# A change to a kernel

A Trainium2 kernel in raw Bass. Each change is traced through the code before it is run; then its result is given, and at the end why.

## The inputs

From the reference program:

~~~python
kernel_name = 'mk_macaron_d2_jaxref_r4_a1a2ec'
~~~

The reference program's inputs, by name, type and shape:

~~~text
L0_attn_x: float32 [8, 512, 256]
L0_attn_Wv: float32 [256, 256]
L0_attn_Wk: float32 [256, 256]
L0_attn_bk: float32 [256]
L0_attn_Wq: float32 [256, 256]
L0_attn_bq: float32 [256]
L0_attn_Wo: float32 [256, 256]
L0_ffn_w_gate: float32 [704, 256]
L0_ffn_w_up: float32 [704, 256]
L0_ffn_w_down: float32 [256, 704]
L1_attn_wq: float32 [256, 256]
L1_attn_aq: float32 [16, 256]
L1_attn_bq: float32 [256, 16]
L1_attn_wk: float32 [256, 256]
L1_attn_ak: float32 [16, 256]
L1_attn_bk: float32 [256, 16]
L1_attn_wv: float32 [256, 256]
L1_attn_av: float32 [16, 256]
L1_attn_bv: float32 [256, 16]
L1_attn_wo: float32 [256, 256]
L1_attn_ao: float32 [16, 256]
L1_attn_bo: float32 [256, 16]
L1_ffn_gamma_x: float32 [256]
L1_ffn_gamma_slot: float32 [256]
L1_ffn_slot_embeds: float32 [8, 128, 256]
L1_ffn_w1: float32 [256, 1024]
L1_ffn_w2: float32 [1024, 256]
~~~

## The kernel

This version passes the check below. Parts that the changes do not touch are left out, as marked.

~~~python
from contextlib import ExitStack
import numpy as np
import concourse.bass as bass
from concourse import mybir
B, T, D, P = 8, 512, 256, 128
NT = T // P
F, FC = 704, 6
FH = F // 2
NS, HID = 1024, 1024
NH, HD = 16, 16
VN = 2 * HD + 1
GROUP = (4, 2, 1, 1)
# ... lines 13 to 24 stand in the diff
PACE = {"f0": 45.0, "a0": 46.0, "a1": 110.0, "f1": 110.0}
LAST = {"f0": 62.0, "a0": 45.0, "a1": 145.0, "f1": 150.0}
# ... lines 27 to 47 left out
def at_a0(b):
    return AT["a0", b]
# ... lines 50 to 73 left out
W_SPLIT = {k: i + 1 for i, k in enumerate(("q", "k", "v", "o", "w1", "w2"))}
# ... lines 75 to 77 left out
def shape_constants():
# ... lines 79 to 88 stand in the diff
    for h in range(2):
# ... lines 90 to 100 left out
    def wait_ge(self, name, value):
        if value <= 0:
            return
        if self.notes is not None:
            self.notes.append(("wait", name, value))
        elif self.seen.get(name, 0) < value:
            self.eng.wait_ge(self.sems[name], value)
            self.seen[name] = value
    def tick(self):
        self.own += 1
        return self.own
# ... lines 112 to 119 left out
    def after(self, i, name, value):
        if self.q.notes is not None:
            self.q.notes.append(("after", i, name, value))
        self.free[i] = (name, value)
# ... lines 124 to 129 left out
    def then_inc(self, sem, by=1):
        self.notes[-1][3:5] = [self.names[id(sem)], by]
# ... lines 132 to 144 left out
    def activation(self, out, src, func, scale=1.0, bias=0.0, accum_out=None):
        plain = func in (mybir.ActivationFunctionType.Copy, mybir.ActivationFunctionType.Relu)
        return self.note((150 if accum_out is None else 330) + self.each(out, 0.853), None if plain else func)
    def tensor_copy(self, out, src):
        return self.vec(out, 0.75)
    def tensor_tensor(self, out, l, r, op):
        return self.note(630) if op == mybir.AluOpType.pow else self.vec(out)
    def tensor_scalar(self, out, *args):
        return self.note(150 + self.each(out, 3.75)) if self.kind == "pool" else self.vec(out, 0.55)
    def scalar_tensor_tensor(self, out, *args):
        return self.vec(out)
# ... lines 156 to 165 left out
    def dma_start(self, out, src, **kw):
        return self.note(60)
# ... lines 168 to 279 left out
def chain(stage, n):
    for i in range(n):
        yield from stage(i)
def bc(ap, n):
    return ap.unsqueeze(len(ap.shape)).broadcast_to(list(ap.shape) + [n])
# ... lines 285 to 291 stand in the diff
        def sb(name, shape, dt, st=ctx):
# ... lines 293 to 306 stand in the diff
                "a1_s2", "a1_ex", "a1_ph", "a1_pl", "a1_av", "a1_ri", "a1_c0", "a1_ca", "a1_c", "a1_cT", "a1_ch",
# ... lines 308 to 313 left out
        cst = sb("cst", [P, C_ALL], f32)
# ... lines 315 to 320 stand in the diff
        w1a = {n: [sb(f"a1w{n}{m}", [P, 2, D], f16) for m in "hl"] for n in "qkvo"}
        se = [sb(f"f1se{n}", [P, 2, NS], f16) for n in "hl"]
        w1 = [sb(f"f1w1{n}", [P, 2, HID], f16) for n in "hl"]
        w2 = [sb(f"f1w2{n}", [P, 8, D], f16) for n in "hl"]
        ln = {}
# ... lines 326 to 335 left out
        stA, stB, stC, stD = ExitStack(), ExitStack(), ExitStack(), ExitStack()
        a1 = {"xh": sb("a1xh", [P, 2, D], f32, stC), "xT": sb("a1xT", [P, 2, 2, T], f16, stC), "st": sb("a1st", [P, 2, 2, T], f16, stC),
              "Q": sb("a1Q", [P, 8, T], f16, stC), "K": sb("a1K", [P, 8, T], f16, stC), "V": sb("a1V", [P, 2, NT, NH, VN], f16, stC),
              "PT": sb("a1PT", [P, 2, 2, T], f32, stC), "pr": sb("a1pr", [P, 2, 2, 2, T], f16, stC),
              "nm": sb("a1nm", [P, 2, 8, NT], f32, stC),
              "mh": sb("a1mh", [P, 8, NT], f16, stC), "mt": sb("a1mt", [P, 2, 2, 4 * NT], f32, stC), "mr": sb("a1mr", [64, 2, P], f16, stC),
              "ri": sb("a1ri", [P, 2, 8], f32, stC), "c": sb("a1c", [P, 2, P], f32, stC), "cT": sb("a1cT", [P, 2, 2, T], f16, stC)}
# ... lines 343 to 345 left out
        f0 = {"xh": sb("f0xh", [P, 2, D], f32, stA), "Yx": sb("f0Yx", [P, 2 * D], f32, stA), "Mx": sb("f0Mx", [P, 2 * D], f32, stA),
              "scx": sb("f0scx", [P, 2, 2 * D // 16], f32, stA), "xT": sb("f0xT", [P, 2, 2, 2, 2 * P], f16, stA),
              "h": sb("f0h", [P, 3, F], f32, stA), "Y": sb("f0Y", [P, 2, FC * P], f32, stA), "M": sb("f0M", [P, 2, F], f32, stA),
              "sc": sb("f0sc", [P, 2, 2, F // 16], f32, stA), "hT": sb("f0hT", [P, 2, 2, FC * P], f16, stA),
              "gap": sb("f0gap", [P, 704], f32, stA)}
        w0 = {n: [sb(f"a0w{n}{m}", [P, 2, D], f16, stB) for m in "hl"] for n in "qkvo"}
# ... lines 352 to 358 stand in the diff
        wide = sb("wraw", [P, 4096], f32, stB)
# ... lines 360 to 367 left out
        xn = sb("f1xn", [P, NT, D], f32, stD)
# ... lines 369 to 379 left out
        wY = f0["h"][:, :, :].rearrange("p i n -> p (i n)")
        wM = f0["Y"][:, :, :].rearrange("p i n -> p (i n)")
# ... lines 382 to 385 left out
        gslot = wst[:, 256:512]
# ... lines 387 to 389 left out
        psum = ctx.enter_context(nc.psum_tensor("psum", [P, 8, 512], f32))
# ... lines 391 to 417 left out
        def sync(e, q, banks):
# ... lines 419 to 427 left out
            def weights():
# ... lines 429 to 441 left out
                for i, nm in enumerate(("L0_attn_bq", "L0_attn_bk")):
                    e.dma_start(bias0[:, i, :], a[nm].rearrange("(k p) -> p k", p=P),
# ... lines 444 to 453 stand in the diff
                e.dma_start(raw_se.rearrange("p (j d) -> p j d", d=D),
                            a["L1_ffn_slot_embeds"].rearrange("e t d -> (e t) d").rearrange("(j p) d -> p j d", p=P)).then_inc(s["w_dma2"], 16)
# ... lines 456 to 487 left out
        def tensor(e, q, banks):
# ... lines 489 to 491 left out
            def three(out, lh, ll, rh, rl, start, stop):
                e.matmul(out, lh, rh, start=start, stop=False)
                e.matmul(out, lh, rl, start=False, stop=False)
                return e.matmul(out, ll, rh, start=False, stop=stop)
# ... lines 496 to 636 left out
            def a0_blocks(b):
                S = at_a0(b)
                xT, kf, kT, qT = a0["xT"], a0["kf"], a0["kT"], a0["qT"]
                for n in range(NT):
# ... lines 641 to 650 left out
                    if n < NT - 1:
# ... lines 652 to 654 left out
                            ins = tr(v[:, D + c * P:D + (c + 1) * P], kf[:, c, ns])
# ... lines 656 to 662 stand in the diff
# ... lines 663 to 665 left out
                    ins.then_inc(s["a0_a"])
                    banks.after(5, "a0_af", i + 1)
# ... lines 668 to 681 stand in the diff
                    ins.then_inc(s["a0_y"])
                    banks.after(6, "a0_yl", i + 1)
                    if n < NT - 1:
                        yield N + 6.2
                        q.wait_ge("a0_nl", 3 * b + n + 1)
                        kn = a0["kn"][:, n % 2, :, :]
# ... lines 688 to 694 stand in the diff
                S = at_a0(b)
# ... lines 696 to 746 left out
            def a1_first(b):
                S = at_a1(b)
                for c in range(2):
                    for g, (t, j0, n) in enumerate(A1_GROUPS):
# ... lines 751 to 754 left out
                        W = (t + 1) * P
# ... lines 756 to 775 left out
            def a1_second(b):
                S = at_a1(b)
                for c in range(2):
                    for g, (t, j0, n) in enumerate(A1_GROUPS):
                        yield S + a1_s2_at(c, g)
                        q.wait_ge(f"a1_m{c}", 64 * (b + 1))
                        W = (t + 1) * P
# ... lines 783 to 795 left out
            def a1_values(b):
                S = at_a1(b)
                for c in range(2):
                    for g, (t, j0, n) in enumerate(A1_GROUPS):
# ... lines 800 to 805 left out
                        W = (t + 1) * P
                        slot = ((2 * b + c) * NG + g) % 2
                        for i in range(n):
                            for odd in range(2):
                                h = 2 * (j0 + i) + odd
                                for kb in range(t + 1):
                                    for m in range(2):
                                        ins = e.matmul(cv[:, h, :], a1["pr"][:, slot, m, odd, i * W + kb * P:i * W + (kb + 1) * P],
# ... lines 814 to 820 stand in the diff
# ... lines 821 to 837 left out
            def f1_front(j):
# ... lines 839 to 845 stand in the diff
                        ins = tr(v[:, t * P:(t + 1) * P], xn[:, t, k * P:(k + 1) * P])
# ... lines 847 to 979 left out
            return [weights(),
                  *[chain(z, 2 * B) for z in (f0_tokens, f0_gate, f0_down)],
# ... lines 982 to 995 stand in the diff
                    q.wait_ge("w_T", g + 1)
# ... lines 997 to 999 left out
                    else:
                        src, dst = halves(key, psum[:, g % 8, :])
                        e.activation(dst[0], src, ACT.Copy, scale=1.0 if key[0] == "se" else WS).then_inc(s["w_h"])
# ... lines 1003 to 1019 stand in the diff
                        q.wait_ge("f0_u", 4 * (f - 1) + 2 * tp + 2)
                    e.activation(f0["xT"][:, tp, 0, :, :], psum[:, 0, :].rearrange("p (k n) -> p k n", k=2), ACT.Copy, scale=XS).then_inc(s["f0_xh"])
            def f0_hidden(f):
                S = at_f0(f)
                for t in range(NT):
# ... lines 1025 to 1028 left out
                    q.wait_ge("f0_g", ft + 1)
                    if ft >= 3:
# ... lines 1031 to 1040 stand in the diff
                    ft = 4 * f + t
                    G = S + 10.0 + 10.0 * t
                    for p in range(2):
# ... lines 1044 to 1049 left out
                        e.activation(f0["hT"][:, t % 2, 0, cs], src, ACT.Copy, scale=HS)
# ... lines 1051 to 1056 stand in the diff
                    e.activation(a0["xT"][:, 0, k, :], psum[:, 4 + k, :], ACT.Copy).then_inc(s["a0_xh"])
# ... lines 1058 to 1064 stand in the diff
            def a0_qk(b):
                S = at_a0(b)
                for g in range(4):
# ... lines 1068 to 1075 stand in the diff
                        e.activation(a0["kT"][:, 0, c, :], a0["kf"][:, c, :], ACT.Copy, scale=QS).then_inc(s["a0_kh"])
            def a0_blocks(b):
                S = at_a0(b)
                for n in range(NT):
                    N = S + 12.0 + 7.0 * n
                    i = 4 * b + n
# ... lines 1082 to 1104 stand in the diff
                                 scale=YS / (AS * VS)).then_inc(s["a0_yh"])
                    if n < NT - 1:
                        yield N + 7.9
                        q.wait_ge("a0_S", 3 * b + n + 1)
                        e.activation(a0["Sr"][:, m, 0, :, :], a0["S"][:, :, :], ACT.Copy, scale=SS / (QS * VS)).then_inc(s["a0_Sh"])
# ... lines 1110 to 1115 stand in the diff
                                 ACT.Copy).then_inc(s["a1_xh"])
# ... lines 1117 to 1164 left out
            def f1_front(j):
                S = at_f1(j)
                for k in range(2):
                    yield S + 7.3 + 1.0 * k
# ... lines 1169 to 1175 stand in the diff
                    t, hf = divmod(n, 2)
# ... lines 1177 to 1252 left out
        def vector(e, q, banks):
            def weights():
# ... lines 1255 to 1257 left out
                e.tensor_copy(idb[:, :], cst[:, C_ID:C_ID + P]).then_inc(s["w_k"])
                for i, (key, w) in enumerate((("gate", 1280), ("up", 1280), ("tail", 512), ("down", 1408))):
# ... lines 1260 to 1266 left out
                    e.tensor_scalar(sc_, sc_, 1.0 / 6.0, 1e-12, ALU.mult, ALU.max).then_inc(s["dve"])
# ... lines 1268 to 1281 stand in the diff
                        yield 6.0
                    q.wait_ge("w_q", i + 1)
            def weight_halves():
                for g, key in enumerate(W_GROUPS):
# ... lines 1286 to 1295 left out
                    if key == ("down", 3):
                        q.wait_ge("w_l", W_L[key])
                        e.memset(wd[0][0:64, FC - 1, :], 0.0).then_inc(s["w_k"])
                        e.memset(wd[1][0:64, FC - 1, :], 0.0).then_inc(s["w_k"])
# ... lines 1300 to 1311 stand in the diff
                    e.bn_stats(wst[:, 8 * j:8 * j + 6], raw_se[:, j * D:(j + 1) * D]).then_inc(s["dve"])
# ... lines 1313 to 1321 left out
                e.tensor_tensor(mn[:, :], mn[:, :], m8[:, :, 1], ALU.add).then_inc(s["w_sq"])
# ... lines 1323 to 1332 left out
                    e.scalar_tensor_tensor(sj, sj, mn[:, j:j + 1], gslot, ALU.mult, ALU.mult).then_inc(s["w_se"])
            def normalize(c, b, up_to):
# ... lines 1335 to 1340 left out
                for t in range(NT):
# ... lines 1342 to 1351 stand in the diff
                yield S
                if f < B:
# ... lines 1354 to 1372 stand in the diff
                    e.tensor_scalar(c_, c_, 1.0 / 6.0, 1e-12, ALU.mult, ALU.max).then_inc(s["dve"])
# ... lines 1374 to 1387 stand in the diff
                    e.scalar_tensor_tensor(xT[:, 1, :, :], psum[:, 0, :].rearrange("p (k n) -> p k n", k=2), XS, xT[:, 0, :, :],
                                           ALU.mult, ALU.subtract).then_inc(s["f0_xl"])
            def f0_hidden(f):
                S = at_f0(f)
                for t in range(NT):
# ... lines 1393 to 1401 left out
                    e.scalar_tensor_tensor(h3, psum[:, 2:4, 0:FH], 1.0 / (XS * WS), h3, ALU.mult, ALU.mult).then_inc(s["f0_th"])
# ... lines 1403 to 1409 left out
                    e.tensor_scalar(c_, c_, 1.0 / 6.0, 1e-12, ALU.mult, ALU.max).then_inc(s["dve"])
# ... lines 1411 to 1428 stand in the diff
                    ft = 4 * f + t
# ... lines 1430 to 1432 left out
                    e.scalar_tensor_tensor(x, psum[:, 2, 0:D], 0.5 / (HS * WS), x, ALU.mult, ALU.add).then_inc(s["f0_xu"])
            def a0_front(b):
# ... lines 1435 to 1460 stand in the diff
                    e.scalar_tensor_tensor(a0["kT"][:, 1, c, :], a0["kf"][:, c, :], QS, a0["kT"][:, 0, c, :],
                                           ALU.mult, ALU.subtract).then_inc(s["a0_kl"])
            def a0_blocks(b):
                S = at_a0(b)
                for n in range(NT):
# ... lines 1466 to 1481 stand in the diff
                    e.scalar_tensor_tensor(yT[:, 1, :, qrows(n)], psum[:, 6, 0:D].rearrange("p (c t) -> p c t", c=2), YS / (AS * VS),
# ... lines 1483 to 1496 left out
            def a0_update(b):
                S = at_a0(b)
                for t in range(NT):
# ... lines 1500 to 1506 stand in the diff
                e.memset(a1["K"][32:64, :, :], MAXROW).then_inc(s["a1_on"])
# ... lines 1508 to 1511 left out
            def a1_front(b):
# ... lines 1513 to 1526 stand in the diff
                    e.tensor_tensor(a1["xT"][:, 1, :, ts], psum[:, 2, :].rearrange("p (k n) -> p k n", k=2), a1["xT"][:, 0, :, ts],
# ... lines 1528 to 1532 left out
                    e.scalar_tensor_tensor(a1["st"][:, i % 2, 1, :], psum[:, 2, :], (0.25, 1.0)[k] / WS,
                                           a1["st"][:, i % 2, 0, :], ALU.mult, ALU.subtract).then_inc(s["a1_sl"])
# ... lines 1535 to 1572 left out
            def a1_ctx(b):
                S = at_a1(b)
                cT = a1["cT"]
                for c in range(2):
                    for t in range(NT):
                        n = 8 * b + 4 * c + t
# ... lines 1579 to 1592 stand in the diff
                        if c == 1:
# ... lines 1594 to 1597 left out
            def f1_front(j):
# ... lines 1599 to 1626 left out
                if j == 0:
# ... lines 1628 to 1638 stand in the diff
                    e.tensor_tensor(f1xT[:, 1, k, :], psum[:, 4 + k, :], f1xT[:, 0, k, :], ALU.subtract).then_inc(s["f1_xl"])
# ... lines 1640 to 1739 left out
        def gpsimd(e, q, banks):
            def powers(c, up_to, done, n, rms=False):
# ... lines 1742 to 1744 left out
# ... lines 1745 to 1751 stand in the diff
            def a0_powers(b):
# ... lines 1753 to 1763 left out
                e.tensor_tensor(wst[:, 120:128], mn[:, :], wst[:, 112:120], ALU.pow).then_inc(s["w_pw"])
# ... lines 1765 to 1770 left out
                    e.tensor_tensor(blocks16(v), blocks16(f0["Yx"][:, :]), bc(f0["scx"][:, 0, :], 16), ALU.mult).then_inc(s["f0_xq"])
# ... lines 1772 to 1780 left out
            def f0_halves(f):
                S = at_f0(f)
                for t in range(NT):
                    ft = 4 * f + t
                    G = S + 10.0 + 10.0 * t
                    for p in range(2):
                        cs = slice(4 * P * p, 4 * P * p + (4 * P, 2 * P)[p])
                        yield G + 16.5 + 1.2 * p
# ... lines 1789 to 1805 stand in the diff
# ... lines 1806 to 1815 left out
            def f1_mlp(j):
                S = at_f1(j)
                for c in range(4):
                    for hp in range(4):
                        yield S + 50.0 + 20.0 * c + 1.6 * hp + 3.2
                        q.wait_ge("f1_hh", 16 * j + 4 * c + hp + 1)
# ... lines 1822 to 1828 stand in the diff
# ... lines 1829 to 1857 left out
~~~

## The check

Each version is built for the chip and then run in the instruction-level simulator with its race detector on. The run must end, and the outputs must be finite and agree with the reference within bounds. A version can fail by a data race, a semaphore race, a deadlock, NaN or inf, wrong values, a read of memory that it has not written, or a refusal by the build. The simulator fills memory that was never written with NaN and refuses most reads of bytes that still belong to an earlier tile.

## Change 1, to the kernel above

~~~diff
--- before.py
+++ after.py
@@ -13,12 +13,12 @@
 DECAY = 0.99
 MAXROW = 4096.0
 WS, XS, HS = 64.0, 64.0, 16.0
-QS, AS, VS, SS, YS = 1024.0, 64.0, 256.0, 16.0, 16.0
+QS, AS, VS, SS, YS = 1024.0, 16.0, 256.0, 4.0, 4.0
 SLS, VA = 16.0, 16.0
 BETA = DECAY ** P
-C_ID, C_ROW, C_MASK, C_VB, C_MAG, C_BF = 0, 128, 256, 384, 385, 386
+C_ID, C_MASK, C_KB, C_OUT, C_BF = 0, 128, 256, 257, 258
 C_ALL = C_BF + 288
-MAGIC = 1.5 * 2.0 ** 22
+MAGIC = 2.0 ** 23 / 1.9
 TIE = 1.0 - 2.0 ** -22
 FULL = slice(0, T)
 T0 = 55.0
@@ -79,10 +79,9 @@
     i = np.arange(P, dtype=np.float64)
     c = np.zeros((P, C_ALL), np.float64)
     c[:, C_ID:C_ID + P] = np.eye(P)
-    c[:, C_ROW:C_ROW + P] = QS * DECAY ** i[None, :]
     c[:, C_MASK:C_MASK + P] = np.where(i[:, None] <= i[None, :], AS / (QS * QS) * DECAY ** (-i[:, None]), 0.0)
-    c[:, C_VB] = DECAY * DECAY ** (P - 1 - i)
-    c[:, C_MAG] = -MAGIC
+    c[:, C_KB] = QS * DECAY * DECAY ** (P - 1 - i)
+    c[:, C_OUT] = DECAY ** i / (YS * WS)
     c = c.astype(np.float32)
     neg = np.where(i[None, :] <= i[:, None], 0.0, -1e30).astype(np.float32)
     m = np.zeros((P, 2, 2, P), np.float32)
@@ -285,7 +284,7 @@
 def blocks16(ap):
     return ap.rearrange("p (n k) -> p n k", k=16)
 def build(nc, a):
-    f32, bf16, f16, u32 = mybir.dt.float32, mybir.dt.bfloat16, mybir.dt.float16, mybir.dt.uint32
+    f32, bf16, f16 = mybir.dt.float32, mybir.dt.bfloat16, mybir.dt.float16
     ALU, ACT, AX = mybir.AluOpType, mybir.ActivationFunctionType, mybir.AxisListType.X
     ctx = ExitStack()
     with ctx:
@@ -293,14 +292,14 @@
             return st.enter_context(nc.sbuf_tensor(name, shape, dt))
         s = {}
         for name in (
-                "dve", "w_dma", "w_dma2", "w_dma3", "w_qm", "w_qr", "w_q", "w_sq", "w_pw", "w_se", "w_T", "w_h", "w_l", "w_b",
-                "w_sh", "w_sl", "w_k",
+                "dve", "w_dma", "w_dma2", "w_dma3", "w_qy", "w_qr", "w_q", "w_sq", "w_pw", "w_se", "w_T", "w_h", "w_l", "w_b",
+                "w_sh", "w_sl", "w_k", "w_g",
                 "xin0", "xin1", "xin2", "xin3", "out",
                 "ln_ve", "ln_rs", "a0_ve", "a0_rs",
-                "f0_xm", "f0_xr", "f0_xy", "f0_xq", "f0_xT", "f0_xh", "f0_xl", "f0_g", "f0_u", "f0_si", "f0_th",
+                "f0_xn", "f0_xm", "f0_xr", "f0_xy", "f0_xq", "f0_xT", "f0_xh", "f0_xl", "f0_g", "f0_u", "f0_si", "f0_th",
                 "f0_hm", "f0_hr", "f0_hy", "f0_hq", "f0_hT", "f0_hY", "f0_hl", "f0_dn", "f0_xu",
-                "a0_xn", "a0_xT", "a0_xh", "a0_xl", "a0_pj", "a0_sg", "a0_qr", "a0_qh", "a0_ql", "a0_kh", "a0_kl",
-                "a0_v", "a0_kt", "a0_a", "a0_vf", "a0_vb", "a0_vh", "a0_vl", "a0_nh", "a0_nl", "a0_af", "a0_ah",
+                "a0_xn", "a0_xT", "a0_xh", "a0_xl", "a0_pj", "a0_sg", "a0_qh", "a0_ql", "a0_kh", "a0_kl",
+                "a0_v", "a0_kt", "a0_a", "a0_vh", "a0_vl", "a0_nh", "a0_nl", "a0_af",
                 "a0_al", "a0_y", "a0_yh", "a0_yl", "a0_kv", "a0_S", "a0_Sh", "a0_Sl", "a0_o", "a0_xu",
                 "a1_xn", "a1_xT", "a1_xh", "a1_xl", "a1_pj", "a1_sh", "a1_sl", "a1_q0", "a1_q1", "a1_k0", "a1_k1",
                 "a1_on", "a1_v", "a1_vh", "a1_vl", "a1_s1", "a1_m", "a1_mt", "a1_mT", "a1_mr", "a1_m0", "a1_m1",
@@ -315,6 +314,7 @@
         idb = sb("idb", [P, P], bf16)
         pw = sb("pw", [P, 8], f32)
         gx = sb("gx", [P, D], f32)
+        g1 = sb("g1", [P, 2], f32)
         xb = sb("x", [P, B, NT, D], f32)
         ident = cst[:, C_ID:C_ID + P]
         neg = cst[:, C_BF:C_ALL].bitcast(bf16)
@@ -352,7 +352,7 @@
         bias0 = sb("a0b", [P, 2, 2], f32, stB)
         a0 = {"xh": sb("a0xh", [P, NT, D], f32, stB), "xT": sb("a0xT", [P, 2, 2, T], f16, stB), "qT": sb("a0qT", [P, 2, 2, T], f16, stB),
               "kf": sb("a0kf", [P, 2, T], f32, stB), "kT": sb("a0kT", [P, 2, 2, T], f16, stB), "qf": sb("a0qf", [P, 2, T], f32, stB),
-              "kn": sb("a0kn", [P, 2, 2, D], f16, stB), "vf": sb("a0vf", [P, 2, 2, D], f32, stB), "v": sb("a0v", [P, 2, 2, 2, D], f16, stB),
+              "kn": sb("a0kn", [P, 2, 2, D], f16, stB), "vf": sb("a0vf", [P, 2, 2, D], f32, stB), "v": sb("a0v", [P, 2, 2, D], f16, stB),
               "af": sb("a0af", [P, 2, P], f32, stB), "a": sb("a0a", [P, 2, 2, P], f16, stB), "S": sb("a0S", [P, 2, D], f32, stB),
               "Sr": sb("a0Sr", [P, 2, 2, 2, D], f16, stB)}
         yT = a0["xh"][:, :, :].rearrange("p t d -> p (t d)").bitcast(f16).rearrange("p (m c t) -> p m c t", m=2, c=2)
@@ -444,10 +444,12 @@
                                 allow_slow_non_contiguous=True).then_inc(s["w_dma2"], 16)
                 e.dma_start(gslot, a["L1_ffn_gamma_slot"].partition_broadcast(P)).then_inc(s["w_dma2"], 16)
                 e.dma_start(gx[:, :], a["L1_ffn_gamma_x"].partition_broadcast(P)).then_inc(s["w_dma2"], 16)
+                e.dma_start(g1[:, :], a["L1_ffn_gamma_x"].rearrange("(k p) -> p k", p=P),
+                            allow_slow_non_contiguous=True).then_inc(s["w_dma2"], 16)
                 e.dma_start(raw_w1.rearrange("p (k n) -> p k n", k=2),
                             a["L1_ffn_w1"].rearrange("(k p) n -> p k n", p=P)).then_inc(s["w_dma2"], 16)
                 yield 45.0
-                q.wait_ge("w_dma2", 144)
+                q.wait_ge("w_dma2", 160)
                 q.wait_ge("w_T", W_N["down", 3])
                 e.dma_start(raw_w2.rearrange("p (j d) -> p j d", d=D),
                             a["L1_ffn_w2"].rearrange("(j p) d -> p j d", p=P)).then_inc(s["w_dma2"], 16)
@@ -656,7 +658,7 @@
                         ins.then_inc(s["a0_kt"])
                         banks.after(4, "a0_nl", 3 * b + n + 1)
                     else:
-                        banks.after(4, "a0_vf", i + 1)
+                        banks.after(4, "a0_vl", i + 1)
                     yield N + 2.5
                     q.wait_ge("a0_ql", 2 * b + 2)
                     q.wait_ge("a0_kl", 2 * b + 2)
@@ -668,14 +670,14 @@
                     yield N + 5.2
                     q.wait_ge("a0_vl", i + 1)
                     q.wait_ge("a0_al", i + 1)
-                    vv, am = a0["v"][:, n % 2, :, :, :], a0["a"][:, n % 2, :, :]
+                    vv, am = a0["v"][:, n % 2, :, :], a0["a"][:, n % 2, :, :]
                     if n > 0:
                         q.wait_ge("a0_Sl", 3 * b + n)
                         Sr = a0["Sr"][:, (n - 1) % 2, :, :, :]
                     v = bank(6)
                     for c in range(2):
                         cs = slice(c * P, (c + 1) * P)
-                        ins = three(v[:, cs], vv[:, 0, 0, cs], vv[:, 1, 0, cs], am[:, 0, :], am[:, 1, :], True, n == 0)
+                        ins = three(v[:, cs], vv[:, 0, cs], vv[:, 1, cs], am[:, 0, :], am[:, 1, :], True, n == 0)
                         if n > 0:
                             for d in range(2):
                                 ins = three(v[:, cs], Sr[:, 0, d, cs], Sr[:, 1, d, cs], qT[:, 0, d, ns], qT[:, 1, d, ns], False, d == 1)
@@ -688,7 +690,7 @@
                         v = bank(7)
                         for c in range(2):
                             cs = slice(c * P, (c + 1) * P)
-                            ins = three(v[:, c * D:(c + 1) * D], kn[:, 0, cs], kn[:, 1, cs], vv[:, 0, 1, :], vv[:, 1, 1, :], True, True)
+                            ins = three(v[:, c * D:(c + 1) * D], kn[:, 0, cs], kn[:, 1, cs], vv[:, 0, :], vv[:, 1, :], True, True)
                         ins.then_inc(s["a0_kv"])
                         banks.after(7, "a0_S", 3 * b + n + 1)
             def a0_out(b):
@@ -814,7 +816,7 @@
                                                        a1["V"][:, b % 2, kb, 8 * c + h, :], start=kb == 0 and m == 0, stop=kb == t and m == 1)
                         ins.then_inc(s["a1_av"])
                         if g == a1_last_group(t):
-                            banks.after(3, "a1_ca", 8 * b + 4 * c + t + 1)
+                            banks.after(3, "a1_c", 8 * b + 4 * c + t + 1)
             def a1_out(b):
                 S = at_a1(b)
                 cT = a1["cT"]
@@ -839,7 +841,7 @@
                 S = at_f1(j)
                 for k in range(2):
                     yield S + 6.5 + 0.8 * k
-                    q.wait_ge("f1_u", j + 1)
+                    q.wait_ge("f1_u", 4 * j + 4)
                     bk = 4 + k
                     v = bank(bk)
                     for t in range(NT):
@@ -982,14 +984,17 @@
                   *[chain(z, B) for z in (a0_front, a0_blocks, a0_out, a1_front, a1_first, a1_maxima, a1_second, a1_values, a1_out)],
                   *[chain(z, 2 * B) for z in (f1_front, f1_slots, f1_slots2, f1_second, f1_mlp, f1_combine)]]
         def scalar(e, q, banks):
+            def scaled(c, b, out, t):
+                st, mv, ve, rstd = ln[c]
+                return e.activation(out, xb[:, b, t, :], ACT.Identity, bias=rstd[:, 1, t:t + 1], scale=rstd[:, 0, t:t + 1])
             def weights():
                 yield 0.0
                 q.wait_ge("w_dma", 96)
                 for i, (key, n) in enumerate((("gate", 1280), ("up", 1280), ("tail", 512), ("down", 1408))):
                     yield (5.0, 12.0, 19.0, 28.0)[i]
-                    m2 = wM[0:64 if key == "tail" else P, 0:n]
-                    q.wait_ge("w_qm", i + 1)
-                    e.activation(m2, m2, ACT.Relu, scale=MAGIC, bias=cst[0:m2.shape[0], C_MAG:C_MAG + 1]).then_inc(s["w_qr"])
+                    rows = slice(0, 64 if key == "tail" else P)
+                    q.wait_ge("w_qy", i + 1)
+                    e.activation(wM[rows, 0:n], wY[rows, 0:n], ACT.Abs, scale=MAGIC).then_inc(s["w_qr"])
             def weight_halves():
                 for g, key in enumerate(W_GROUPS):
                     yield w_at(key) + 1.0
@@ -1003,17 +1008,26 @@
             def straight():
                 for i, key in enumerate(W_SPLIT):
                     yield 44.0 + 2.0 * i
-                    q.wait_ge("w_dma2", 176 if key == "w2" else 144)
+                    q.wait_ge("w_dma2", 192 if key == "w2" else 160)
                     src, dst = raw_split(key)
-                    e.activation(dst[0], src, ACT.Copy, scale=WS).then_inc(s["w_sh"])
+                    if key == "w1":
+                        q.wait_ge("w_g", 1)
+                        for k in range(2):
+                            e.activation(dst[0][:, k, :], src[:, k, :], ACT.Copy, scale=g1[:, k:k + 1]).then_inc(s["w_sh"])
+                    else:
+                        e.activation(dst[0], src, ACT.Copy, scale=WS).then_inc(s["w_sh"])
             def f0_tokens(f):
                 S = at_f0(f)
                 for tp in range(2):
                     n = 2 * f + tp
+                    yield S + 2.0 + 20.0 * tp
+                    q.wait_ge("ln_rs", 2 * (f + 1))
+                    q.wait_ge("f0_xT", n)
+                    for i in range(2):
+                        scaled("x", f % B, f0["xh"][:, i, :], 2 * tp + i).then_inc(s["f0_xn"])
                     yield S + 4.0 + 20.0 * tp
-                    q.wait_ge("w_dma", 96)
                     q.wait_ge("f0_xm", n + 1)
-                    e.activation(f0["Mx"][:, :], f0["Mx"][:, :], ACT.Relu, scale=MAGIC, bias=cst[:, C_MAG:C_MAG + 1]).then_inc(s["f0_xr"])
+                    e.activation(f0["Mx"][:, :], f0["Yx"][:, :], ACT.Abs, scale=MAGIC).then_inc(s["f0_xr"])
                     yield S + 7.8 + 20.0 * tp
                     q.wait_ge("f0_xT", n + 1)
                     if f > 0:
@@ -1031,10 +1045,9 @@
                         q.wait_ge("f0_hT", 2 * (ft - 2))
                     e.activation(f0["h"][:, ft % 3, :].rearrange("p (i n) -> p i n", i=2), psum[:, 0:2, 0:FH], ACT.Silu,
                                  scale=1.0 / (XS * WS)).then_inc(s["f0_si"])
-                    yield G + 8.0
+                    yield G + 7.2
                     q.wait_ge("f0_hm", ft + 1)
-                    m2 = f0["M"][:, t % 2, :]
-                    e.activation(m2, m2, ACT.Relu, scale=MAGIC, bias=cst[:, C_MAG:C_MAG + 1]).then_inc(s["f0_hr"])
+                    e.activation(f0["M"][:, t % 2, :], f0["Y"][:, t % 2, 0:F], ACT.Abs, scale=MAGIC).then_inc(s["f0_hr"])
             def f0_halves(f):
                 S = at_f0(f)
                 for t in range(NT):
@@ -1051,6 +1064,11 @@
                         e.activation(f0["Y"][:, t % 2, cs], src, ACT.Copy, scale=HS).then_inc(s["f0_hY"])
             def a0_front(b):
                 S = at_a0(b)
+                yield S + 2.0
+                q.wait_ge("a0_rs", 2 * (b + 1))
+                q.wait_ge("a0_xu", 4 * b)
+                for t in range(NT):
+                    scaled("a", b, a0["xh"][:, t, :], t).then_inc(s["a0_xn"])
                 for k in range(2):
                     yield S + 4.3 + 1.0 * k
                     q.wait_ge("a0_xT", 2 * b + k + 1)
@@ -1058,7 +1076,7 @@
                 for g in range(4):
                     i, c = divmod(g, 2)
                     yield S + 8.0 + 1.5 * g
-                    q.wait_ge("w_dma2", 144)
+                    q.wait_ge("w_dma2", 160)
                     q.wait_ge("a0_pj", 4 * b + g + 1)
                     f = a0["qf"][:, c, :] if i == 0 else a0["kf"][:, c, :]
                     e.activation(f, psum[:, (6, 7, 4, 5)[g], :], ACT.Sigmoid, bias=bias0[:, i, c:c + 1], scale=1.0 / WS).then_inc(s["a0_sg"])
@@ -1068,8 +1086,8 @@
                     i, c = divmod(g, 2)
                     if i == 0:
                         yield S + 9.4 + 1.5 * g
-                        q.wait_ge("a0_qr", 2 * b + c + 1)
-                        e.activation(a0["qT"][:, 0, c, :], a0["qf"][:, c, :], ACT.Copy).then_inc(s["a0_qh"])
+                        q.wait_ge("a0_sg", 4 * b + c + 1)
+                        e.activation(a0["qT"][:, 0, c, :], a0["qf"][:, c, :], ACT.Copy, scale=QS).then_inc(s["a0_qh"])
                     else:
                         yield S + 8.8 + 1.5 * g
                         q.wait_ge("a0_sg", 4 * b + g + 1)
@@ -1082,23 +1100,15 @@
                     m = n % 2
                     yield N + 1.0
                     q.wait_ge("a0_v", i + 1)
-                    if n < NT - 1:
-                        q.wait_ge("a0_kt", 3 * b + n + 1)
-                    q.wait_ge("a0_vl", i - 1)
-                    e.activation(a0["vf"][:, m, 0, :], psum[:, 4, 0:D], ACT.Copy, scale=float(1.0 - DECAY) * VS / WS).then_inc(s["a0_vf"])
-                    if n < NT - 1:
-                        yield N + 1.6
-                        q.wait_ge("a0_kv", 3 * b + n - 1 if n > 1 else 3 * b)
-                        e.activation(a0["kn"][:, m, 0, :], psum[:, 4, D:2 * D], ACT.Copy, scale=QS).then_inc(s["a0_nh"])
-                    yield N + 2.8
-                    q.wait_ge("a0_vb", i + 1)
                     q.wait_ge("a0_y", i - 1)
                     if n > 1:
                         q.wait_ge("a0_kv", 3 * b + n - 1)
-                    e.activation(a0["v"][:, m, 0, :, :], a0["vf"][:, m, :, :], ACT.Copy).then_inc(s["a0_vh"])
-                    yield N + 3.9
-                    q.wait_ge("a0_af", i + 1)
-                    e.activation(a0["a"][:, m, 0, :], a0["af"][:, m, :], ACT.Copy).then_inc(s["a0_ah"])
+                    e.activation(a0["v"][:, m, 0, :], psum[:, 4, 0:D], ACT.Copy, scale=float(1.0 - DECAY) * VS / WS).then_inc(s["a0_vh"])
+                    if n < NT - 1:
+                        yield N + 1.6
+                        q.wait_ge("a0_kt", 3 * b + n + 1)
+                        q.wait_ge("a0_kv", 3 * b + n - 1 if n > 1 else 3 * b)
+                        e.activation(a0["kn"][:, m, 0, :], psum[:, 4, D:2 * D], ACT.Copy, scale=cst[:, C_KB:C_KB + 1]).then_inc(s["a0_nh"])
                     yield N + 6.2
                     q.wait_ge("a0_y", i + 1)
                     e.activation(yT[:, 0, :, qrows(n)], psum[:, 6, 0:D].rearrange("p (c t) -> p c t", c=2), ACT.Copy,
@@ -1110,6 +1120,12 @@
             def a1_front(b):
                 S = at_a1(b)
                 for tp in range(2):
+                    yield S + 2.2 + 3.0 * tp
+                    q.wait_ge("f0_xu", 2 * B * NT)
+                    q.wait_ge("ln_rs", 2 * (2 * B + b + 1))
+                    q.wait_ge("a1_xT", 2 * b + tp)
+                    for i in range(2):
+                        scaled("x", b, a1["xh"][:, i, :], 2 * tp + i).then_inc(s["a1_xn"])
                     yield S + 4.2 + 3.0 * tp
                     q.wait_ge("a1_xT", 2 * b + tp + 1)
                     e.activation(a1["xT"][:, 0, :, 2 * tp * P:(2 * tp + 2) * P], psum[:, 2, :].rearrange("p (k n) -> p k n", k=2),
@@ -1169,7 +1185,7 @@
                     q.wait_ge("f1_xT", 2 * j + k + 1)
                     e.activation(f1xT[:, 0, k, :], psum[:, 4 + k, :], ACT.Copy).then_inc(s["f1_xh"])
                 yield S + 9.5
-                q.wait_ge("f1_u", j + 1)
+                q.wait_ge("f1_u", 4 * j + 4)
                 q.wait_ge("f1_sl", 8 * j)
                 e.activation(xn_h[:, :, 0:D], xn[:, :, :], ACT.Copy).then_inc(s["f1_nh"])
                 for n in range(8):
@@ -1268,14 +1284,12 @@
                     q.wait_ge("dve", q.tick())
                     e.reciprocal(rc_, sc_).then_inc(s["dve"])
                     q.wait_ge("dve", q.tick())
-                    e.scalar_tensor_tensor(blocks16(y2), blocks16(src), -TIE, bc(rc_, 16), ALU.mult, ALU.mult).then_inc(s["dve"])
-                    q.wait_ge("dve", q.tick())
-                    e.tensor_scalar(m2.bitcast(u32), y2.bitcast(u32), 0x7F800000, None, ALU.bitwise_and).then_inc(s["w_qm"])
+                    e.scalar_tensor_tensor(blocks16(y2), blocks16(src), -TIE, bc(rc_, 16), ALU.mult, ALU.mult).then_inc(s["w_qy"])
                     yield (5.5, 12.5, 19.5, 28.5)[i]
                     q.wait_ge("w_qr", i + 1)
-                    e.scalar_tensor_tensor(y2, m2, MAGIC, y2, ALU.add, ALU.add).then_inc(s["dve"])
+                    e.scalar_tensor_tensor(y2, m2, MAGIC, y2, ALU.max, ALU.add).then_inc(s["dve"])
                     q.wait_ge("dve", q.tick())
-                    e.scalar_tensor_tensor(y2, m2, MAGIC, y2, ALU.add, ALU.subtract).then_inc(s["dve"])
+                    e.scalar_tensor_tensor(y2, m2, MAGIC, y2, ALU.max, ALU.subtract).then_inc(s["dve"])
                     q.wait_ge("dve", q.tick())
                     e.tensor_tensor(blocks16(src), blocks16(y2), bc(sc_, 16), ALU.mult).then_inc(s["w_q"])
                     if key == "gate":
@@ -1300,12 +1314,23 @@
             def straight():
                 for i, key in enumerate(W_SPLIT):
                     yield 45.0 + 2.0 * i
-                    q.wait_ge("w_sh", i + 1)
                     src, dst = raw_split(key)
-                    e.scalar_tensor_tensor(dst[1], src, WS, dst[0], ALU.mult, ALU.subtract).then_inc(s["w_sl"])
+                    if key == "w1":
+                        q.wait_ge("w_sh", i + 2)
+                        for k in range(2):
+                            ins = e.scalar_tensor_tensor(dst[1][:, k, :], src[:, k, :], g1[:, k:k + 1], dst[0][:, k, :], ALU.mult, ALU.subtract)
+                    else:
+                        q.wait_ge("w_sh", i + 1 + (i > W_SPLIT["w1"] - 1))
+                        ins = e.scalar_tensor_tensor(dst[1], src, WS, dst[0], ALU.mult, ALU.subtract)
+                    ins.then_inc(s["w_sl"])
             def slot_weights():
+                yield 33.0
+                q.wait_ge("w_dma2", 160)
+                e.tensor_scalar(g1[:, :], g1[:, :], WS, None, ALU.mult).then_inc(s["w_g"])
+                e.tensor_tensor(gslot, gslot, gx[:, :], ALU.mult).then_inc(s["dve"])
+                q.tick()
                 yield 40.0
-                q.wait_ge("w_dma2", 176)
+                q.wait_ge("w_dma2", 192)
                 e.memset(wst[:, 112:120], 0.5).then_inc(s["dve"])
                 q.tick()
                 for j in range(8):
@@ -1342,10 +1367,10 @@
                     e.bn_aggr(mv[:, t, :], st[:, t, :]).then_inc(s["dve"])
                     k = q.tick()
                 q.wait_ge("dve", k)
+                if c != "p":
+                    e.tensor_scalar(ve[:, 1, :], mv[:, :, 0], -1.0, None, ALU.mult).then_inc(s["dve"])
+                    q.wait_ge("dve", q.tick())
                 e.tensor_scalar(ve[:, 0, :], mv[:, :, 1], 1e-5, None, ALU.add).then_inc(s[up_to])
-            def scaled(c, b, out, t, row):
-                st, mv, ve, rstd = ln[c]
-                return e.tensor_scalar(out, xb[:, b, t, :], mv[:, t, 0:1], rstd[:, row, t:t + 1], ALU.subtract, ALU.mult)
             def f0_tokens(f):
                 S = at_f0(f)
                 b = f % B
@@ -1354,19 +1379,15 @@
                     q.wait_ge(f"xin{b % 4}", 16 * (b // 4 + 1))
                 else:
                     q.wait_ge("a0_xu", 4 * b + 4)
+                q.wait_ge("f0_xn", 4 * f)
                 normalize("x", b, "ln_ve")
                 xh, Yx, Mx = f0["xh"], f0["Yx"][:, :], f0["Mx"][:, :]
                 v = xh[:, :, :].rearrange("p t d -> p (t d)")
                 c_, r_ = f0["scx"][:, 0, :], f0["scx"][:, 1, :]
                 for tp in range(2):
                     n = 2 * f + tp
-                    yield S + 2.0 + 20.0 * tp
-                    q.wait_ge("ln_rs", f + 1)
-                    q.wait_ge("f0_xT", n)
-                    for i in range(2):
-                        scaled("x", b, xh[:, i, :], 2 * tp + i, 0).then_inc(s["dve"])
-                        k = q.tick()
-                    q.wait_ge("dve", k)
+                    yield S + 2.8 + 20.0 * tp
+                    q.wait_ge("f0_xn", 2 * n + 2)
                     q.wait_ge("f0_xq", n)
                     e.tensor_reduce(c_, blocks16(v), AX, ALU.max, apply_absolute_value=True).then_inc(s["dve"])
                     q.wait_ge("dve", q.tick())
@@ -1374,14 +1395,12 @@
                     q.wait_ge("dve", q.tick())
                     e.reciprocal(r_, c_).then_inc(s["dve"])
                     q.wait_ge("dve", q.tick())
-                    e.scalar_tensor_tensor(blocks16(Yx), blocks16(v), -TIE, bc(r_, 16), ALU.mult, ALU.mult).then_inc(s["dve"])
-                    q.wait_ge("dve", q.tick())
-                    e.tensor_scalar(Mx.bitcast(u32), Yx.bitcast(u32), 0x7F800000, None, ALU.bitwise_and).then_inc(s["f0_xm"])
+                    e.scalar_tensor_tensor(blocks16(Yx), blocks16(v), -TIE, bc(r_, 16), ALU.mult, ALU.mult).then_inc(s["f0_xm"])
                     yield S + 4.6 + 20.0 * tp
                     q.wait_ge("f0_xr", n + 1)
-                    e.scalar_tensor_tensor(Yx, Mx, MAGIC, Yx, ALU.add, ALU.add).then_inc(s["dve"])
+                    e.scalar_tensor_tensor(Yx, Mx, MAGIC, Yx, ALU.max, ALU.add).then_inc(s["dve"])
                     q.wait_ge("dve", q.tick())
-                    e.scalar_tensor_tensor(Yx, Mx, MAGIC, Yx, ALU.add, ALU.subtract).then_inc(s["f0_xy"])
+                    e.scalar_tensor_tensor(Yx, Mx, MAGIC, Yx, ALU.max, ALU.subtract).then_inc(s["f0_xy"])
                     yield S + 8.4 + 20.0 * tp
                     q.wait_ge("f0_xh", n + 1)
                     xT = f0["xT"][:, tp, :, :, :]
@@ -1411,18 +1430,14 @@
                     q.wait_ge("dve", q.tick())
                     e.reciprocal(r_, c_).then_inc(s["dve"])
                     q.wait_ge("dve", q.tick())
-                    e.scalar_tensor_tensor(blocks16(Y), blocks16(h), -TIE, bc(r_, 16), ALU.mult, ALU.mult).then_inc(s["dve"])
+                    e.scalar_tensor_tensor(blocks16(Y), blocks16(h), -TIE, bc(r_, 16), ALU.mult, ALU.mult).then_inc(s["f0_hm"])
+                    yield G + 8.5
+                    q.wait_ge("f0_hr", ft + 1)
+                    e.scalar_tensor_tensor(Y, M, MAGIC, Y, ALU.max, ALU.add).then_inc(s["dve"])
                     k = q.tick()
-                    yield G + 7.2
+                    yield G + 9.4
                     q.wait_ge("dve", k)
-                    e.tensor_scalar(M.bitcast(u32), Y.bitcast(u32), 0x7F800000, None, ALU.bitwise_and).then_inc(s["f0_hm"])
-                    yield G + 9.2
-                    q.wait_ge("f0_hr", ft + 1)
-                    e.scalar_tensor_tensor(Y, M, MAGIC, Y, ALU.add, ALU.add).then_inc(s["dve"])
-                    k = q.tick()
-                    yield G + 10.2
-                    q.wait_ge("dve", k)
-                    e.scalar_tensor_tensor(Y, M, MAGIC, Y, ALU.add, ALU.subtract).then_inc(s["f0_hy"])
+                    e.scalar_tensor_tensor(Y, M, MAGIC, Y, ALU.max, ALU.subtract).then_inc(s["f0_hy"])
             def f0_update(f):
                 S = at_f0(f)
                 for t in range(NT):
@@ -1435,26 +1450,17 @@
                 S = at_a0(b)
                 yield S
                 q.wait_ge("f0_xu", 4 * b + 4)
-                q.wait_ge("a0_xu", 4 * b)
+                q.wait_ge("a0_xn", 4 * b)
                 normalize("a", b, "a0_ve")
-                yield S + 2.0
-                q.wait_ge("a0_rs", b + 1)
-                for t in range(NT):
-                    scaled("a", b, a0["xh"][:, t, :], t, 0).then_inc(s["a0_xn"])
                 for k in range(2):
                     yield S + 5.0 + 1.0 * k
                     q.wait_ge("a0_xh", 2 * b + k + 1)
                     e.tensor_tensor(a0["xT"][:, 1, k, :], psum[:, 4 + k, :], a0["xT"][:, 0, k, :], ALU.subtract).then_inc(s["a0_xl"])
-                row = cst[:, C_ROW:C_ROW + P].unsqueeze(1).broadcast_to([P, NT, P])
                 for c in range(2):
-                    yield S + 8.7 + 1.5 * c
-                    q.wait_ge("a0_sg", 4 * b + c + 1)
-                    f = a0["qf"][:, c, :]
-                    q4 = f.rearrange("p (n t) -> p n t", t=P)
-                    e.tensor_tensor(q4, q4, row, ALU.mult).then_inc(s["a0_qr"])
                     yield S + 10.3 + 1.5 * c
                     q.wait_ge("a0_qh", 2 * b + c + 1)
-                    e.tensor_tensor(a0["qT"][:, 1, c, :], f, a0["qT"][:, 0, c, :], ALU.subtract).then_inc(s["a0_ql"])
+                    e.scalar_tensor_tensor(a0["qT"][:, 1, c, :], a0["qf"][:, c, :], QS, a0["qT"][:, 0, c, :],
+                                           ALU.mult, ALU.subtract).then_inc(s["a0_ql"])
                 for c in range(2):
                     yield S + 12.7 + 1.5 * c
                     q.wait_ge("a0_kh", 2 * b + c + 1)
@@ -1466,16 +1472,23 @@
                     N = S + 12.0 + 7.0 * n
                     i = 4 * b + n
                     m = n % 2
+                    yield N + 2.0
+                    q.wait_ge("a0_vh", i + 1)
+                    e.scalar_tensor_tensor(a0["v"][:, m, 1, :], psum[:, 4, 0:D], float(1.0 - DECAY) * VS / WS, a0["v"][:, m, 0, :],
+                                           ALU.mult, ALU.subtract).then_inc(s["a0_vl"])
                     if n < NT - 1:
                         yield N + 2.4
                         q.wait_ge("a0_nh", 3 * b + n + 1)
-                        e.scalar_tensor_tensor(a0["kn"][:, m, 1, :], psum[:, 4, D:2 * D], QS, a0["kn"][:, m, 0, :],
+                        q.wait_ge("a0_vl", i + 1)
+                        e.scalar_tensor_tensor(a0["kn"][:, m, 1, :], psum[:, 4, D:2 * D], cst[:, C_KB:C_KB + 1], a0["kn"][:, m, 0, :],
                                                ALU.mult, ALU.subtract).then_inc(s["a0_nl"])
                     yield N + 3.3
                     q.wait_ge("a0_a", i + 1)
+                    q.wait_ge("a0_y", i - 1)
                     e.tensor_tensor(a0["af"][:, m, :], psum[:, 5, 0:P], cst[:, C_MASK:C_MASK + P], ALU.mult).then_inc(s["a0_af"])
-                    yield N + 4.5
-                    q.wait_ge("a0_ah", i + 1)
+                    q.wait_ge("a0_af", i + 1)
+                    e.tensor_copy(a0["a"][:, m, 0, :], a0["af"][:, m, :]).then_inc(s["dve"])
+                    q.wait_ge("dve", q.tick())
                     e.tensor_tensor(a0["a"][:, m, 1, :], a0["af"][:, m, :], a0["a"][:, m, 0, :], ALU.subtract).then_inc(s["a0_al"])
                     yield N + 6.9
                     q.wait_ge("a0_yh", i + 1)
@@ -1500,7 +1513,7 @@
                     yield S + 42.0 + 0.7 * t
                     q.wait_ge("a0_o", 4 * b + t + 1)
                     x = xb[:, b, t, :]
-                    e.scalar_tensor_tensor(x, psum[:, 4 + t, 0:D], 1.0 / (YS * WS), x, ALU.mult, ALU.add).then_inc(s["a0_xu"])
+                    e.scalar_tensor_tensor(x, psum[:, 4 + t, 0:D], cst[:, C_OUT:C_OUT + 1], x, ALU.mult, ALU.add).then_inc(s["a0_xu"])
             def a1_constants():
                 yield at_a1(0) - 5.0
                 q.wait_ge("f0_xu", 2 * B * NT)
@@ -1513,14 +1526,10 @@
                 S = at_a1(b)
                 yield S
                 q.wait_ge("f1_xu", 4 * (b + 1))
-                q.wait_ge("f0_xu", 2 * B * NT)
+                q.wait_ge("f0_xn", 8 * B)
+                q.wait_ge("a1_xn", 4 * b)
                 normalize("x", b, "ln_ve")
                 for tp in range(2):
-                    yield S + 2.2 + 3.0 * tp
-                    q.wait_ge("ln_rs", 2 * B + b + 1)
-                    q.wait_ge("a1_xT", 2 * b + tp)
-                    for i in range(2):
-                        scaled("x", b, a1["xh"][:, i, :], 2 * tp + i, 0).then_inc(s["a1_xn"])
                     yield S + 5.0 + 3.0 * tp
                     q.wait_ge("a1_xh", 2 * b + tp + 1)
                     ts = slice(2 * tp * P, (2 * tp + 2) * P)
@@ -1579,14 +1588,15 @@
                         A = S + a1_done_at(c, t)
                         cv = psum[:, 3, 0:8 * VN].rearrange("p (h n) -> p h n", h=8)
                         ri, c3 = a1["ri"][:, t % 2, :], a1["c"][:, t % 2, :].rearrange("p (h d) -> p h d", d=HD)
+                        cs = psum[:, 3, 8 * VN:8 * VN + P].rearrange("p (h d) -> p h d", d=HD)
                         yield A + 0.8
                         q.wait_ge("a1_av", (2 * b + c) * NG + a1_last_group(t) + 1)
                         e.reciprocal(ri, cv[:, :, HD]).then_inc(s["a1_ri"])
                         yield A + 1.7
                         q.wait_ge("a1_c0", n + 1)
-                        e.tensor_tensor(c3, cv[:, :, 0:HD], c3, ALU.add).then_inc(s["a1_ca"])
+                        e.tensor_tensor(cs, cv[:, :, 0:HD], c3, ALU.add).then_inc(s["a1_ca"])
                         q.wait_ge("a1_ca", n + 1)
-                        e.tensor_tensor(c3, c3, bc(ri, HD), ALU.mult).then_inc(s["a1_c"])
+                        e.tensor_tensor(c3, cs, bc(ri, HD), ALU.mult).then_inc(s["a1_c"])
                         yield A + 4.2
                         q.wait_ge("a1_ch", n + 1)
                         e.tensor_tensor(cT[:, 1, c, qrows(t)], psum[:, 2, 0:P], cT[:, 0, c, qrows(t)], ALU.subtract).then_inc(s["a1_cl"])
@@ -1628,11 +1638,7 @@
                     e.memset(xn_h[:, :, D:D + 1], 1.0).then_inc(s["dve"])
                     q.wait_ge("dve", q.tick())
                 for t in range(NT):
-                    scaled("p", b, xn[:, t, :], t, 2).then_inc(s["dve"])
-                    k = q.tick()
-                q.wait_ge("dve", k)
-                q.wait_ge("w_dma2", 176)
-                e.tensor_tensor(xn[:, :, :], xn[:, :, :], gx[:, :].unsqueeze(1).broadcast_to([P, NT, D]), ALU.mult).then_inc(s["f1_u"])
+                    e.tensor_scalar(xn[:, t, :], xb[:, b, t, :], mv[:, t, 0:1], rstd[:, 2, t:t + 1], ALU.subtract, ALU.mult).then_inc(s["f1_u"])
                 for k in range(2):
                     yield S + 8.0 + 1.0 * k
                     q.wait_ge("f1_xh", 2 * j + k + 1)
@@ -1745,7 +1751,11 @@
                 ins = e.tensor_tensor(rstd[:, 0, :], ve[:, 0, :], pw[:, 0:4], ALU.pow)
                 if rms:
                     ins = e.tensor_tensor(rstd[:, 1, :], mv[:, :, 1], pw[:, 4:8], ALU.pow)
-                ins.then_inc(s[done])
+                    ins.then_inc(s[done])
+                else:
+                    ins.then_inc(s[done])
+                    q.wait_ge(done, 2 * n - 1)
+                    e.tensor_tensor(rstd[:, 1, :], ve[:, 1, :], rstd[:, 0, :], ALU.mult).then_inc(s[done])
             def f0_powers(f):
                 yield at_f0(f) + 1.5
                 powers("x", "ln_ve", "ln_rs", f + 1)
@@ -1789,17 +1799,6 @@
                         q.wait_ge("f0_hY", 2 * ft + p + 1)
                         e.tensor_tensor(f0["hT"][:, t % 2, 1, cs], f0["Y"][:, t % 2, cs], f0["hT"][:, t % 2, 0, cs],
                                         ALU.subtract).then_inc(s["f0_hl"])
-            def a0_values(b):
-                S = at_a0(b)
-                for n in range(NT):
-                    N = S + 12.0 + 7.0 * n
-                    i, m = 4 * b + n, n % 2
-                    yield N + 2.0
-                    q.wait_ge("a0_vf", i + 1)
-                    e.tensor_scalar(a0["vf"][:, m, 1, :], a0["vf"][:, m, 0, :], cst[:, C_VB:C_VB + 1], None, ALU.mult).then_inc(s["a0_vb"])
-                    yield N + 3.6
-                    q.wait_ge("a0_vh", i + 1)
-                    e.tensor_tensor(a0["v"][:, m, 1, :, :], a0["vf"][:, m, :, :], a0["v"][:, m, 0, :, :], ALU.subtract).then_inc(s["a0_vl"])
             def a1_probs(b):
                 S = at_a1(b)
                 for c in range(2):
@@ -1822,7 +1821,7 @@
                         e.tensor_tensor(hT1[:, 1, 2 * hp:2 * hp + 2, :], gg[:, hp % 2, :, :], hT1[:, 0, 2 * hp:2 * hp + 2, :],
                                         ALU.subtract).then_inc(s["f1_hl"])
             return [weights(), *[chain(z, 2 * B) for z in (f0_powers, f0_products, f0_hidden, f0_halves)],
-                  *[chain(z, B) for z in (a0_powers, a0_values, a1_powers, a1_probs)],
+                  *[chain(z, B) for z in (a0_powers, a1_powers, a1_probs)],
                   *[chain(z, 2 * B) for z in (f1_powers, f1_mlp)]]
         order, _ = rehearse({"sp": sync, "pool": gpsimd, "act": scalar, "dve": vector, "pe": tensor}, s)
         block = ctx.enter_context(nc.Block())
~~~

### Trace

1. Hunks in order.
 - Constants: AS, SS, YS, MAGIC and the `cst` columns. `C_ROW`, `C_VB` and `C_MAG` go; `C_KB` and `C_OUT` arrive.
 - Semaphores: `w_qm`, `a0_qr`, `a0_vf`, `a0_vb`, `a0_ah` go; `w_qy`, `w_g`, `f0_xn` arrive. SBUF: `g1` added, `a0v` halved.
 - Sync: one more DMA on `w_dma2`, threshold 160.
 - PE: bank 4 released by `a0_vl` at n=3, bank 3 by `a1_c`; `vv` loses a dimension; `f1_u` counts by four.
 - ACT: `scaled` moves here; Abs replaces Relu; `w1` is split with `g1`; `a0_blocks` makes `vh` straight from bank 4.
 - DVE: rounding by max, gamma folding, `-mean` in `ve[:, 1]`, `vl` from bank 4, `a` high half, `C_OUT` in the update, `cs` in bank 3, shorter `f1_front`.
 - Pool: `rstd[:, 1]` added, `a0_values` removed.

2. Rounding. Does `max(|Y|·MAGIC, MAGIC)` give the steps that the exponent mask gave? MAGIC is 2^23/1.9, about 4415057, above 2^22, so the sum has ulp 0.5 below |Y|=1.9. From 1.9 the ulp is 1, from 3.8 it is 2, and at 6 the constant is about 3.16·2^23, still ulp 2. Values in 1.9 to 2 go to 2 under either step, and 3.8 to 4 go to 4. A sum crossing a binade does so only next to those points. `ALU.subtract` takes c − (c+Y), undoing the sign of `-TIE`. Values hold.

3. Rounding order. `Yx` is written with `f0_xm`, ACT waits n+1, writes `Mx`, increments `f0_xr`, and DVE waits n+1. Rewriting `Yx` waits `f0_xq` n, and pool reaches that after `f0_xy`. The weights use the same chain through `w_qy`, `w_qr`, `w_q`. Closed.

4. Normalisation. DVE increments `dve` for `ve[:, 1]`, waits for it, then writes `ve[:, 0]` with `ln_ve`. Pool increments `done` twice per call: n=1 waits 1 between them and ends at 2. ACT waits `2 * (f + 1)`: 2 for f=0, 32 for f=15; a1 with b=0 waits 34. Next normalisation: `f0_xn` gains four per f, so `4 * f` covers all earlier ACT reads, and `8 * B` = 64 covers all sixteen. The extent of `ve` in dimension 1 is in a left-out line.

5. `xh` in a0 aliases `yT`. May ACT overwrite it while PE reads `yT`? `q.wait_ge("a0_xu", 4 * b)` follows the update, which waits on `a0_o`. Closed. For `f0["xh"]`, `q.wait_ge("f0_xT", n)` does it.

6. Startup counts. Ten DMAs make 160; `w2` is issued after that wait and makes 192. `w_g` is incremented after `g1` is scaled by WS, and ACT waits for it. `w_sh`: q, k, v, o give 4, `w1` gives 6, `w2` gives 7. DVE waits 6 at i=4 and 5+1+1=7 at i=5. `gslot` takes one `dve` and one tick. Gamma on rows (k p) of `w1` and on the slot embeddings replaces gamma on `xn`. `f1_u` goes up four per j and both printed readers wait `4 * j + 4`.

7. Retention arithmetic. Dropping the row factor from q is paid back by `C_OUT` = DECAY^i/(YS·WS), on token partitions. `C_KB` carries DECAY^(P−i), which `C_VB` carried. Scales: SS·QS = 4096 and AS·VS = 4096, so the two parts of bank 6 agree. The f16 `a` is at most about 16·3.6·256, near 14700, below the f16 limit. Closed.

8. The `a` path. `af` then `a[:, m, 0]` then `a[:, m, 1]` on DVE, each with a wait; reuse waits `a0_y` i−1, the matmul two trips back. PE waits `a0_al`. Closed.

9. Bank 3 in `a1_ctx`. `cs` covers fp32 columns 264 to 391 of 512. Each DVE instruction has one PSUM tensor input (`cv`, then `cs`), `cs` is written before it is read with a wait on `a1_ca`, and PE gets the bank after `a1_c`. Closed.

10. Bank 4 in `a0_blocks`. PE writes values in columns 0:D with `a0_v`, then for n<3 writes `tr(v[:, D + c * P:D + (c + 1) * P], kf[:, c, ns])` into the same bank, ending in `a0_kt`. At n=3 there is `a0_v` but no transpose, so the increment stands apart from `a0_kt`. Before, ACT took `q.wait_ge("a0_kt", 3 * b + n + 1)` ahead of its first read of bank 4. Now that wait sits below, before `a0_nh`. For b=0, n=0 the `vh` activation waits `a0_v` 1; the `a0_y` wait is −1 and is skipped. Can PE be writing bank 4 then? The left-out lines 652-653 may hold a PE wait, but it cannot be on this read or its successors: in the earlier version ACT's read of the values waited for `a0_kt`. The new order leaves the transposes and the `vh` read unordered. For b=1, n=1 (i=5) the waits are `a0_v` 6 and `a0_y` 4, neither covering the transposes counted as `a0_kt` 5.

11. Do the disjoint columns save it? The Trainium skill, PSUM page, says a TensorE write and a ScalarE read of one bank × quadrant collide even at disjoint columns, the hardware neither stalling nor arbitrating. All 128 partitions are used on both sides. So step 10 is a bank conflict.

12. A second pair. ACT issues `vh`, then `nh`, which reads columns D:2D of bank 4 after `a0_kt`. DVE's `vl` reads columns 0:D of bank 4 after `a0_vh` i+1 only. Nothing orders `nh` and `vl`: `nh` waits `a0_kt` and `a0_kv`, not `a0_vl`. The same page counts ACT and DVE reads of one bank as a collision too. `nl` waits both `a0_nh` and `a0_vl`, so it is safe, and so is the release of bank 4 by `a0_nl`.

13. Reuse of `v`. At n=2, `a0_kv` 3b+1 covers the state product of n=0 and `a0_y` i−1 its output. At n=0 the last state product precedes `a0_v` on PE, whose matmuls complete in program order. Closed.

14. Weighing. Counts, arithmetic and SBUF reuse hold where printed. The fault is bank 4: PE transposes against ACT's `vh` read, in three of four blocks of each batch, with ACT `nh` against DVE `vl` beside it. The missing order exists on every schedule; that the detector objects to accesses at disjoint columns is the remaining doubt. The forecast is a PSUM bank conflict reported as a data race.

Verdict before the run: it fails with a data race (chance of passing: 36 in 100).

### Result

The version failed with a data race.

~~~text
PsumBankConflict: PSUM bank conflict (core 0): Activation READ(psum) and the earlier PE WRITE(psum) both use PSUM bank 4, partitions 0-31, and nothing orders them: the earlier instruction is PE instruction #436 and engine Activation is only synchronized with PE instructions through #428.
Prior Instruction I-14912 :  PE Matmult out=[dt.float32@psum_set+2432:[[4096, 128], [1, 128]]] in=[dt.float32@cst_set:[[546, 128], [1, 128]], dt.float32@a0kf_set+512:[[1024, 128], [1, 128]]] start_tensor_calc=True stop_tensor_calc=True is_transpose=True tile_size=(128, 128) tile_position=(0, 0)  update:S[s_a0_kt]++1
Current Instruction I-2116 : ACT Activation wait:S[s_a0_v]>=1 out=[dt.float16@a0v_set:[[1024, 128], [1, 256]]] in=[dt.float32@psum_set+2048:[[4096, 128], [1, 256]], 0, 0.040000000000000036, 0] func=ActivationFunctionType.Copy  update:S[s_a0_vh]++1
~~~

## Trying a fix

Step 10 found this. PE instruction #436 is the bank 4 transpose carrying `a0_kt`; Activation I-2116 reads columns from 2048 on `s_a0_v`>=1 alone, synchronized with PE only through #428. Step 12's pair, `nh` against `vl` in that bank, needs an order too.

~~~diff
--- before.py
+++ after.py
@@ -1101,4 +1101,6 @@
                     yield N + 1.0
                     q.wait_ge("a0_v", i + 1)
+                    if n < NT - 1:
+                        q.wait_ge("a0_kt", 3 * b + n + 1)
                     q.wait_ge("a0_y", i - 1)
                     if n > 1:
@@ -1107,5 +1109,4 @@
                     if n < NT - 1:
                         yield N + 1.6
-                        q.wait_ge("a0_kt", 3 * b + n + 1)
                         q.wait_ge("a0_kv", 3 * b + n - 1 if n > 1 else 3 * b)
                         e.activation(a0["kn"][:, m, 0, :], psum[:, 4, D:2 * D], ACT.Copy, scale=cst[:, C_KB:C_KB + 1]).then_inc(s["a0_nh"])
@@ -1475,4 +1476,6 @@
                     yield N + 2.0
                     q.wait_ge("a0_vh", i + 1)
+                    if n < NT - 1:
+                        q.wait_ge("a0_nh", 3 * b + n + 1)
                     e.scalar_tensor_tensor(a0["v"][:, m, 1, :], psum[:, 4, 0:D], float(1.0 - DECAY) * VS / WS, a0["v"][:, m, 0, :],
                                            ALU.mult, ALU.subtract).then_inc(s["a0_vl"])
~~~

Bank 4 now passes from PE to ACT after `a0_kt`, from ACT to DVE after `a0_nh`, and back to PE after `a0_nl`; at n=3 `a0_vh` and `a0_vl` do the same without a transpose. No count changes. The new waits look only at earlier stages, `nh` needing the state product two blocks back, so a deadlock is unlikely. A second fault in another part of the large change, or in a left-out line, is the main risk. Chance of passing: 77 in 100.

The patched version passed the check.

The pass confirms the two orders together: `vh` after the transposes, `vl` after `nh`. The `vl` hunk was never run alone, so its need rests on the code and the bank rule, and the patched version was not run on a chip. The patch cures the fault and gives up the overlap of `vh` with the transposes and of `vl` with `nh`. The `a0_nh` wait left before `nl` is now redundant. The printed lines show no other place to mend.

## Why change 1 failed

The rule is in the Trainium skill's PSUM page: two engines may not touch one bank × quadrant at once, even at disjoint columns. Before the change, the `a0_kt` wait ahead of ACT's first read kept PE out of the bank, and only ACT and then DVE read it. By that page the run would be harmed on a chip if the accesses overlap in time: colliding reads mostly return wrong data (not run).

The trace in hindsight. The forecast was right. Step 10 decided it by following the moved `a0_kt` wait, and step 11 supplied the bank rule; the result settles the doubt about disjoint columns in step 14.

The second example in step 10 holds: for b=1, n=1 the transposes are counted as `a0_kt` 3+1+1 = 5, and the waits on `a0_v` 6 and `a0_y` 4 do not cover them.

Step 12's second pair was not reported, but the patched version orders it by an `a0_nh` wait ahead of `vl`. Step 4 left the extent of `ve` open, and step 10 touched left-out lines; the pass shows no fault in either.

Step 6 is wrong in one count: the `w2` DMA brings `w_dma2` from 160 to 176 only, and the `raw_se` DMA printed after it makes 192. A wait for 192 still covers both, so the step's conclusion stands.

To carry over. When a change moves or drops a semaphore wait ahead of a PSUM read or write, check every other engine's access to that bank in the same 32-partition quadrants, other columns included, against the waits that remain.
